# First version of the whole Perceiver-block kernel: cross-attention, grouped-query attention and top-2 expert FFN on hand-synchronised engines under one slot-ordered plan

A Trainium2 kernel in raw Bass, reviewed for correctness before it was run.

## The reference

~~~python
import numpy as np
import jax
import jax.numpy as jnp
def _softmax(x, axis=-1):
    return jax.nn.softmax(x, axis=axis)
def _gelu(x):
    return jax.nn.gelu(x, approximate=True)
def _silu(x):
    return jax.nn.silu(x)
def _sigmoid(x):
    return jax.nn.sigmoid(x)
def _layernorm(x, axis=-1, eps=1e-05):
    m = jnp.mean(x, axis=axis, keepdims=True)
    v = jnp.var(x, axis=axis, keepdims=True)
    return (x - m) / jnp.sqrt(v + eps)
def _scatter_add(tgt, idx, src, axis=0):
    return tgt.at[idx].add(src)
def _segment_sum(src, seg, n):
    return jax.ops.segment_sum(src, seg, n)
kernel_name = 'mk_perceiver_d1_seqx_r8_647c93'
def setup_inputs(seed: int=0):
    np.random.seed(seed)
    _w = jnp.asarray
    def _rec_inputs():
        import jax
        import jax.numpy as jnp
        _rk = jax.random.key(seed)
        x = -0.0003929 + 0.9999 * jax.random.normal(jax.random.fold_in(_rk, 1), (16, 32, 128), jnp.float32)
        _lenS = 32 - jax.random.randint(jax.random.fold_in(_rk, 7), (16,), 0, max(1, 32 // 4) + 1, jnp.int32)
        _lenS2 = 512 - jax.random.randint(jax.random.fold_in(_rk, 8), (16,), 0, max(1, 512 // 4) + 1, jnp.int32)
        _ctx_1024P = jax.random.normal(jax.random.fold_in(_rk, 11), (16, 16, 128), jnp.float32)
        _ctx_1024c = jax.random.dirichlet(jax.random.fold_in(_rk, 511), 0.3 * jnp.ones((16,), jnp.float32), (16, 512))
        _ctx_1024t = jnp.einsum('bsk,bkd->bsd', _ctx_1024c, _ctx_1024P)
        _ctx_1024t = _ctx_1024t * jax.lax.rsqrt(jnp.mean(jnp.square(_ctx_1024t)) + 1e-12) * 0.953939
        ctx_1024 = -3.05549e-07 + 0.0199987 * (_ctx_1024t + 0.3 * jax.random.normal(jax.random.fold_in(_rk, 611), (16, 512, 128), jnp.float32))
        return (x, ctx_1024)
    x, ctx_1024 = _rec_inputs()
    def _L0_xattn_setup():
        import jax, jax.numpy as jnp
        import numpy as np
        E, T, H, F = (8, 256, 128, 512)
        key = jax.random.key(seed)
        k1, k2, k3 = jax.random.split(key, 3)
        x = jax.random.normal(k1, (E, T, H), dtype=jnp.float32)
        w1 = jax.random.normal(k2, (E, F, H), dtype=jnp.float32) * 0.02
        w2 = jax.random.normal(k3, (E, F, H), dtype=jnp.float32) * 0.02
        return {'x': x, 'w1': w1, 'w2': w2}
    _L0_xattn_all = _L0_xattn_setup()
    _L0_xattn_in = {k: v for k, v in _L0_xattn_all.items() if k in ()}
    del _L0_xattn_all
    def _L0_attn_setup():
        import jax, jax.numpy as jnp
        import numpy as np
        import math
        D = 128
        H = 16
        HD = D // H
        NKV = H // 4
        SPARSE_K = 64
        TEMP = 1.0
        EPS = 1e-08
        def rmsnorm(x, w):
            return x * jax.lax.rsqrt(jnp.mean(x * x, axis=-1, keepdims=True) + EPS) * w
        def alibi_bias(n_head, T):
            slopes = 2.0 ** (-(jnp.arange(n_head, dtype=jnp.float32) / (n_head - 1) * 8.0))
            pos = jnp.arange(T)
            dist = jnp.abs(pos[:, None] - pos[None, :]).astype(jnp.float32)
            return -slopes[:, None, None] * dist[None, :, :]
        key = jax.random.key(seed)
        ks = jax.random.split(key, 8)
        B, T = (1, 256)
        s = 0.02
        return {'x': jax.random.normal(ks[0], (B, T, D), dtype=jnp.float32), 'wq': jax.random.normal(ks[1], (D, H * HD), dtype=jnp.float32) * s, 'bq': jnp.zeros((H * HD,), dtype=jnp.float32), 'wkv': jax.random.normal(ks[2], (D, 2 * NKV * HD), dtype=jnp.float32) * s, 'bkv': jnp.zeros((2 * NKV * HD,), dtype=jnp.float32), 'wo': jax.random.normal(ks[3], (H * HD, D), dtype=jnp.float32) * s, 'bo': jnp.zeros((D,), dtype=jnp.float32), 'qn_w': jnp.ones((HD,), dtype=jnp.float32), 'kn_w': jnp.ones((HD,), dtype=jnp.float32)}
    _L0_attn_all = _L0_attn_setup()
    _L0_attn_in = {k: v for k, v in _L0_attn_all.items() if k in ('wq', 'bq', 'wkv', 'bkv', 'wo', 'bo', 'qn_w', 'kn_w')}
    del _L0_attn_all
    def _L0_ffn_setup():
        import jax, jax.numpy as jnp
        import numpy as np
        E, K = (8, 2)
        DM, DE = (128, 352)
        B, S = (1, 256)
        EPS = 1e-06
        def _rmsnorm(x, w):
            var = jnp.mean(jnp.square(x), axis=-1, keepdims=True)
            return x * jax.lax.rsqrt(var + EPS) * w
        key = jax.random.key(seed)
        kx, kg, k1, k2, k3 = jax.random.split(key, 5)
        def kaiming_uniform(k, shape, fan_in):
            bound = 1.0 / np.sqrt(fan_in)
            return jax.random.uniform(k, shape, jnp.float32, -bound, bound)
        return {'x': jax.random.normal(kx, (B, S, DM), jnp.float32), 'gate_w': kaiming_uniform(kg, (E, DM), DM), 'rms_w': jnp.ones((DM,), jnp.float32), 'W1': kaiming_uniform(k1, (E, DE, DM), DE * DM), 'W2': kaiming_uniform(k2, (E, DE, DM), DE * DM), 'W3': kaiming_uniform(k3, (E, DM, DE), DM * DE)}
    _L0_ffn_all = _L0_ffn_setup()
    _L0_ffn_in = {k: v for k, v in _L0_ffn_all.items() if k in ('gate_w', 'rms_w', 'W1', 'W2', 'W3')}
    del _L0_ffn_all
    return {'x': x, 'ctx_1024': ctx_1024, 'L0_attn_wq': _L0_attn_in['wq'], 'L0_attn_bq': _L0_attn_in['bq'], 'L0_attn_wkv': _L0_attn_in['wkv'], 'L0_attn_bkv': _L0_attn_in['bkv'], 'L0_attn_wo': _L0_attn_in['wo'], 'L0_attn_bo': _L0_attn_in['bo'], 'L0_attn_qn_w': _L0_attn_in['qn_w'], 'L0_attn_kn_w': _L0_attn_in['kn_w'], 'L0_ffn_gate_w': _L0_ffn_in['gate_w'], 'L0_ffn_rms_w': _L0_ffn_in['rms_w'], 'L0_ffn_W1': _L0_ffn_in['W1'], 'L0_ffn_W2': _L0_ffn_in['W2'], 'L0_ffn_W3': _L0_ffn_in['W3']}
def reference(x, ctx_1024, L0_attn_wq, L0_attn_bq, L0_attn_wkv, L0_attn_bkv, L0_attn_wo, L0_attn_bo, L0_attn_qn_w, L0_attn_kn_w, L0_ffn_gate_w, L0_ffn_rms_w, L0_ffn_W1, L0_ffn_W2, L0_ffn_W3):
    import jax
    import jax.numpy as jnp
    def _L0_xattn_ref(x, w1, w2):
        import jax, jax.numpy as jnp
        import numpy as np
        E, T, H, F = (8, 256, 128, 512)
        h = jnp.einsum('eth,efh->etf', x, w1)
        a = jax.nn.gelu(h, approximate=True)
        return jnp.einsum('etf,efh->eth', a, w2)
    def _L0_attn_ref(x, wq, bq, wkv, bkv, wo, bo, qn_w, kn_w):
        import jax, jax.numpy as jnp
        import numpy as np
        import math
        D = 128
        H = 16
        HD = D // H
        NKV = H // 4
        SPARSE_K = 64
        TEMP = 1.0
        EPS = 1e-08
        def rmsnorm(x, w):
            return x * jax.lax.rsqrt(jnp.mean(x * x, axis=-1, keepdims=True) + EPS) * w
        def alibi_bias(n_head, T):
            slopes = 2.0 ** (-(jnp.arange(n_head, dtype=jnp.float32) / (n_head - 1) * 8.0))
            pos = jnp.arange(T)
            dist = jnp.abs(pos[:, None] - pos[None, :]).astype(jnp.float32)
            return -slopes[:, None, None] * dist[None, :, :]
        B, T, C = x.shape
        scale = 1.0 / math.sqrt(HD)
        q = (x @ wq + bq).reshape(B, T, H, HD).transpose(0, 2, 1, 3)
        kv = (x @ wkv + bkv).reshape(B, T, 2, NKV, HD)
        k = kv[:, :, 0].transpose(0, 2, 1, 3)
        v = kv[:, :, 1].transpose(0, 2, 1, 3)
        q = rmsnorm(q, qn_w)
        k = rmsnorm(k, kn_w)
        rep = H // NKV
        k = jnp.repeat(k, rep, axis=1)
        v = jnp.repeat(v, rep, axis=1)
        bias = alibi_bias(H, T)
        causal = jnp.triu(jnp.ones((T, T), dtype=bool), 1)
        pre = jnp.einsum('bhqd,bhkd->bhqk', q, k) * scale + bias[None]
        pre = jnp.where(causal, -jnp.inf, pre)
        kk = min(SPARSE_K, T)
        _, topk_idx = jax.lax.top_k(pre, kk)
        bi = jnp.arange(B)[:, None, None, None]
        hi = jnp.arange(H)[None, :, None, None]
        ti = jnp.arange(T)[None, None, :, None]
        sparse_mask = jnp.zeros((B, H, T, T), dtype=bool).at[bi, hi, ti, topk_idx].set(True)
        att = jnp.einsum('bhqd,bhkd->bhqk', q, k) * scale + bias[None]
        att = jnp.where(causal[None, None] | ~sparse_mask, -jnp.inf, att)
        att = jax.nn.softmax(att, axis=-1)
        y = jnp.einsum('bhqk,bhkd->bhqd', att, v)
        y = y.transpose(0, 2, 1, 3).reshape(B, T, C)
        return y @ wo + bo
    def _L0_ffn_ref(x, gate_w, rms_w, W1, W2, W3):
        import jax, jax.numpy as jnp
        import numpy as np
        E, K = (8, 2)
        DM, DE = (128, 352)
        B, S = (1, 256)
        EPS = 1e-06
        def _rmsnorm(x, w):
            var = jnp.mean(jnp.square(x), axis=-1, keepdims=True)
            return x * jax.lax.rsqrt(var + EPS) * w
        y = _rmsnorm(x, rms_w)
        logits = jnp.einsum('bsd,ed->bse', y, gate_w)
        vals, idx = jax.lax.top_k(logits, K)
        w = jax.nn.softmax(vals, axis=-1)
        w_full = jnp.einsum('bsk,bske->bse', w, jax.nn.one_hot(idx, E, dtype=x.dtype))
        up = jnp.einsum('bsd,end->bsen', y, W1)
        gate = jnp.einsum('bsd,end->bsen', y, W2)
        h = jax.nn.silu(up) * gate
        out = jnp.einsum('bsen,emn->bsem', h, W3)
        comb = jnp.einsum('bsem,bse->bsm', out, w_full)
        return x + comb
    x = x + _L0_xattn_ref(_layernorm(x, axis=-1), ctx_1024, ctx_1024)
    x = x + _L0_attn_ref(_layernorm(x, axis=-1), L0_attn_wq, L0_attn_bq, L0_attn_wkv, L0_attn_bkv, L0_attn_wo, L0_attn_bo, L0_attn_qn_w, L0_attn_kn_w)
    x = x + _L0_ffn_ref(_layernorm(x, axis=-1), L0_ffn_gate_w, L0_ffn_rms_w, L0_ffn_W1, L0_ffn_W2, L0_ffn_W3)
    return x
_drawn_inputs = setup_inputs
def setup_inputs(seed=0):
    import zlib
    import numpy as np
    out = dict(_drawn_inputs(seed))
    spreads = {'L0_attn_bq': (0.0, 2.0),
     'L0_attn_bkv': (0.0, 0.407),
     'L0_attn_bo': (0.0, 0.1),
     'L0_attn_qn_w': (1.0, 0.6),
     'L0_attn_kn_w': (1.0, 0.6),
     'L0_ffn_rms_w': (1.0, 0.6)}
    factors = {'L0_attn_wq': 40.051,
     'L0_ffn_gate_w': 42.173,
     'L0_ffn_W1': 39.613,
     'L0_ffn_W2': 39.323,
     'L0_ffn_W3': 39.203,
     'L0_attn_wkv': 2.77}
    for name, (base, spread) in spreads.items():
        noise = np.random.default_rng([zlib.crc32(name.encode()), seed]).standard_normal(out[name].shape)
        drawn = base * np.exp(spread * noise) if base else spread * noise
        out[name] = jnp.asarray(drawn.astype(out[name].dtype))
    for name, factor in factors.items():
        out[name] = (out[name] * factor).astype(out[name].dtype)
    return out
~~~

## The kernel

A first version; none has passed the check yet.

The kernel runs the full block for 512 tokens as four 128-token tiles, staggered four slots apart, with every compute engine walking the same sorted `plan`. Attention is laid out so that one masked matmul gives all scores of a tile and mask columns in `v_all` give the softmax sums. Expert weights are split into float32r high and low parts for three-product matmuls, and the routing weight is applied on GpSimd before the down projection. Freed context buffers are reused for `w3_sb` and `w_bcast`, and PSUM bank reuse is derived from the plan in `FREED_BY`.

~~~python
from contextlib import ExitStack
import concourse.bass as bass
from concourse import mybir
F32 = mybir.dt.float32
F32R = mybir.dt.float32r
U32 = mybir.dt.uint32
ALU = mybir.AluOpType
ACT = mybir.ActivationFunctionType
AX_X = mybir.AxisListType.X
P = 128
LN_EPS, QK_EPS, RMS_EPS = 1e-5, 1e-8, 1e-6
GELU_CUBIC = 0.044715
GELU_SCALE = 0.7978845608028654
STAGE_SLOT = {
    "norm_x": 0, "latents_t": 1, "cross_scores": 2, "gelu_t": 3, "cross_out": 4,
    "norm_1": 5, "qkv": 6, "head_norm": 8, "scores": 8, "probs": 9, "values": 10, "project": 11,
    "norm_2": 12, "tokens_t": 13, "route": 14, "weights_t": 15,
}
SLOT_STRIDE = 4
FFN_START = 20
FFN_PER_SLOT = 3
SPLIT_START = 16
SPLITS_PER_SLOT = 3
RING = 4
SPLIT = 2
def bass_perceiver_block(nc, x, ctx_rows, ctx_cols, wqkv, bqkv, head_w, wo, bo, gate_w, rms_w, w12_d, w3,
                         ident, score_bias, batch_head_mask, value_mask, expert_ids, out):
    N, D = x.shape
    NB, S = ctx_cols.shape[1], ctx_cols.shape[2]
    T = N // NB
    BT = P // T
    NT = N // P
    SC = S // P
    NKV = value_mask.shape[1]
    KV = wqkv.shape[1] - D >> 1
    HD = KV // NKV
    QK = D + KV
    E = gate_w.shape[1]
    CHUNKS = w12_d.shape[2] // P
    DE = w12_d.shape[2] // E
    HALF = 2 * P
    TPH = HALF // P
    HALVES = N // HALF
    YW = KV + NKV
    plan = [(STAGE_SLOT[s] + SLOT_STRIDE * q, q, n, s) for q in range(NT) for n, s in enumerate(STAGE_SLOT)]
    for i in range(HALVES * CHUNKS):
        first = FFN_START + i // FFN_PER_SLOT
        plan.append((max(first, STAGE_SLOT["weights_t"] + 1 + SLOT_STRIDE * (TPH * (i // CHUNKS + 1) - 1)), NT, i, "expert"))
    for i in range(CHUNKS // SPLIT):
        plan.append((SPLIT_START + i // SPLITS_PER_SLOT, NT + 1, i, "split"))
    plan = [(s, n if s in ("expert", "split") else q) for _, q, n, s in sorted(plan)]
    BANKS = [
        {"cross_scores": "act_done", "scores": "pre_done"},
        {"gelu_t": "actT_done", "probs": "probsT_done", "weights_t": "w_bcast_done"},
        {"latents_t": "xnT0_done", "norm_1": "xn1T_rep_done", "tokens_t": "yT_hi_done"},
        {"cross_out": "x1_done", "qkv": "v_biased", "values": "y_heads_done", "project": "x2_done",
         "route": "logits_copied"},
    ]
    FREED_BY = {}
    for bank in BANKS:
        users = [(stage, q) for stage, q in plan if stage in bank]
        for (before, q0), user in zip(users, users[1:]):
            FREED_BY[user] = bank[before], (2 if before == "weights_t" else 1) * (q0 + 1)
    with ExitStack() as stack:
        def sb(name, shape, dt=F32):
            return stack.enter_context(nc.sbuf_tensor(name, shape, dt))
        def pb(name):
            return stack.enter_context(nc.psum_tensor(name, [P, 512], F32))
        def sem(name):
            return stack.enter_context(nc.semaphore(name))
        x_sb = sb("x_sb", [P, NT, D])
        ctx_r = sb("ctx_r", [P, NB, SC, D])
        ctx_c = sb("ctx_c", [P, NB, S])
        wqkv_sb = sb("wqkv_sb", [P, QK + KV])
        bqkv_sb = sb("bqkv_sb", [P, QK + KV])
        head_sb = sb("head_sb", [P, QK])
        wo_sb = sb("wo_sb", [P, D])
        bo_sb = sb("bo_sb", [P, D])
        gate_sb = sb("gate_sb", [P, E])
        rms_sb = sb("rms_sb", [P, D])
        w12 = sb("w12", [P, RING, 2, SPLIT * P])
        w_bcast = ctx_c[:, 0:E, :]
        w3_sb = ctx_r[:, 0:2 * BT, :, :].rearrange("p b c d -> p (b c) d")[:, 0:CHUNKS, :]
        ident_sb = sb("ident_sb", [P, P])
        bias_sb = sb("bias_sb", [P, NKV, T])
        bh_mask = sb("bh_mask", [P, BT * NKV])
        v_mask = sb("v_mask", [P, NKV])
        ids_sb = sb("ids_sb", [P, E])
        w12_hi = sb("w12_hi", [P, 2, CHUNKS * P], F32R)
        w12_lo = sb("w12_lo", [P, 2, CHUNKS * P], F32R)
        stats = sb("stats", [P, 3, NT, 6])
        mean_var = sb("mean_var", [P, 3, NT, 2])
        var_eps = sb("var_eps", [P, 3, NT])
        rstd = sb("rstd", [P, 3, NT])
        minus_half = sb("minus_half", [P, D // HD + NKV])
        xn = sb("xn", [P, 3, NT, D])
        xnT = sb("xnT", [P, 3, NT, P])
        xn1T_rep = sb("xn1T_rep", [P, 2, BT, NKV, T])
        gelu_rows = sb("gelu_rows", [P, 2, S])
        actT = sb("actT", [P, 2, SC, P])
        x1 = sb("x1", [P, NT, D])
        qk = sb("qk", [P, NT, QK])
        qk_sq = sb("qk_sq", [P, 2, QK])
        qk_ms = sb("qk_ms", [P, NT, QK // HD])
        qk_rs = sb("qk_rs", [P, NT, QK // HD])
        v_biased = sb("v_biased", [P, 2, BT, KV])
        v_all = sb("v_all", [P, NT, BT, YW])
        qkT = sb("qkT", [P, NT, QK])
        k_blocks = sb("k_blocks", [P, 2, BT * NKV, T])
        pre = sb("pre", [P, 2, BT * NKV, T])
        row_max = sb("row_max", [P, NT, BT * NKV])
        probs = sb("probs", [P, 2, BT * NKV, T])
        probsT = sb("probsT", [P, 2, BT, P])
        inv_sum = sb("inv_sum", [P, NT, BT, NKV])
        y_heads = sb("y_heads", [P, NT, BT, KV])
        yT_heads = sb("yT_heads", [P, NT, P])
        x1b = sb("x1b", [P, NT, D])
        x2 = sb("x2", [P, NT, D])
        rms = sb("rms", [P, NT, 4])
        y_tok = sb("y_tok", [P, NT, D])
        yT = sb("yT", [P, N])
        yT_hi = sb("yT_hi", [P, N], F32R)
        yT_lo = sb("yT_lo", [P, N], F32R)
        resid = sb("resid", [P, NT, D])
        top = sb("top", [P, NT, 8])
        top_id = sb("top_id", [P, NT, 8], U32)
        top_idf = sb("top_idf", [P, NT, 2])
        pick = sb("pick", [P, 5, NT])
        diff, ratio, denom, p_first, p_second = (pick[:, k, :] for k in range(5))
        w_first = sb("w_first", [P, NT, E])
        w_second = sb("w_second", [P, NT, E])
        w_full = sb("w_full", [P, NT, E])
        logit_sb = sb("logit_sb", [P, NT, E])
        ffn_t = sb("ffn_t", [P, 2, HALF])
        ffn_u = sb("ffn_u", [P, 2, HALF])
        ffn_v = sb("ffn_v", [P, 3, HALF])
        ffn_h = sb("ffn_h", [P, 3, HALF])
        combT = sb("combT", [P, HALVES, HALF])
        row_ps = pb("row_ps")
        wide_ps = pb("wide_ps")
        small_ps = pb("small_ps")
        outs_ps = pb("outs_ps")
        expert_ps = [pb(f"expert_ps{i}") for i in range(3)]
        comb_ps = pb("comb_ps")
        names = """x_in consts_in attn_in ffn_small_in w3_in
            minus_half_set
            stats0_done stats1_done stats2_done mean0_done mean1_done mean2_done var0_done var1_done var2_done
            rstd0_done rstd1_done rstd2_done xn0_done xn1_done xn2_done xnT0_ps xnT1_ps xnT0_done xnT1_done xn1T_rep_done
            h_done sq_done cubic_done th_done act_done actT_ps actT_done cross_done x1_done
            x1b_done head_w_done sums_set qkv_done qk_done qk_sq_done qk_sum_done qk_ms_done qk_rs_done
            v_biased v_done qk_scaled qk_ready qkT_done k_blocks_done s_done pre_done max_done centred_done
            probs_done probsT_ps probsT_done y_done inv_done y_heads_done yT_heads_done o_done x2_done
            rms_steps rms_done y_tok_done resid_done yT_ps yT_done yT_hi_done yT_lo_done
            logits_done logits_copied top_done top_id_done top_idf_done diff_done exp_done denom_done
            p1_done p2_done w_first_done w_second_done w_full_done w_ps w_bcast_done
            w_hi_done w_lo_done gates_ps tanh_done u_done expert_read h_piece_done down_done
            combT_done out_ps out_ready stored""".split()
        s = {n: sem(n) for n in names}
        w12_in = [sem(f"w12_in{n}") for n in range(RING)]
        ctx_in = [sem(f"ctx_in{q}") for q in range(NT)]
        block = stack.enter_context(nc.Block())
        def batches(q):
            return slice(BT * q, BT * q + BT)
        def tile(q):
            return slice(P * q, P * q + P)
        def half(h):
            return slice(HALF * h, HALF * h + HALF)
        def experts_of(c):
            at, found = 0, []
            while at < P:
                e = (c * P + at) // DE
                n = min((e + 1) * DE - c * P, P) - at
                n = min(n, {0: P, 64: 64}.get(at, 32))
                found.append((e, at, n))
                at += n
            return found
        PIECES = []
        for i in range(HALVES * CHUNKS):
            PIECES.append((PIECES[-1] if PIECES else 0) + len(experts_of(i % CHUNKS)))
        @block.sync
        def _(sp):
            sp.dma_start(x_sb[:], x.rearrange("(q p) d -> p q d", p=P)).then_inc(s["x_in"], 16)
            sp.dma_start(ident_sb[:], ident).then_inc(s["consts_in"], 16)
            for q in range(NT):
                sp.dma_start(ctx_c[:, batches(q), :], ctx_cols[:, batches(q), :]).then_inc(ctx_in[q], 16)
                sp.dma_start(ctx_r[:, batches(q), :, :], ctx_rows[:, batches(q), :, :]).then_inc(ctx_in[q], 16)
                if q == 0:
                    sp.dma_start(wqkv_sb[:], wqkv).then_inc(s["attn_in"], 16)
                    sp.dma_start(bqkv_sb[:], bqkv.partition_broadcast(P)).then_inc(s["attn_in"], 16)
                    sp.dma_start(head_sb[:], head_w.partition_broadcast(P)).then_inc(s["attn_in"], 16)
                    sp.dma_start(wo_sb[:], wo).then_inc(s["attn_in"], 16)
                    sp.dma_start(bo_sb[:], bo.partition_broadcast(P)).then_inc(s["attn_in"], 16)
                    sp.dma_start(bias_sb[:], score_bias).then_inc(s["attn_in"], 16)
                    sp.dma_start(bh_mask[:], batch_head_mask).then_inc(s["attn_in"], 16)
                    sp.dma_start(v_mask[:], value_mask).then_inc(s["attn_in"], 16)
                    sp.dma_start(gate_sb[:], gate_w).then_inc(s["ffn_small_in"], 16)
                    sp.dma_start(rms_sb[:], rms_w.partition_broadcast(P)).then_inc(s["ffn_small_in"], 16)
                    sp.dma_start(ids_sb[:], expert_ids.partition_broadcast(P)).then_inc(s["ffn_small_in"], 16)
            for n in range(CHUNKS // SPLIT):
                if n >= RING:
                    sp.wait_ge(s["w_lo_done"], n - RING + 1)
                sp.dma_start(w12[:, n % RING, :, :], w12_d[:, :, n * SPLIT * P:(n + 1) * SPLIT * P]).then_inc(w12_in[n % RING], 16)
                if n == RING - 1:
                    sp.wait_ge(s["cross_done"], 2)
                    sp.dma_start(w3_sb, w3).then_inc(s["w3_in"], 16)
            out_v = out.rearrange("(q p) d -> q p d", p=P)
            for q in range(NT):
                sp.wait_ge(s["out_ready"], q + 1)
                sp.dma_start(out_v[q], resid[:, q, :]).then_inc(s["stored"], 16)
            sp.wait_ge(s["stored"], 16 * NT)
        ATTN_IN, FFN_SMALL_IN = 16 * 8, 16 * 3
        @block.tensor
        def _(pe):
            pe.wait_ge(s["consts_in"], 16)
            def bank_free(stage, q):
                if (stage, q) in FREED_BY:
                    signal, count = FREED_BY[stage, q]
                    pe.wait_ge(s[signal], count)
            def transpose_rows(q, src, src_ready, done, stage):
                pe.wait_ge(src_ready, q + 1)
                bank_free(stage, q)
                pe.transpose(small_ps[:, 0:P], src, ident_sb[:]).then_inc(done, 1)
            def down(i):
                h, c = divmod(i, CHUNKS)
                pe.wait_ge(s["h_piece_done"], PIECES[i])
                if i == 0:
                    pe.wait_ge(s["w3_in"], 16)
                if c == 0 and h:
                    pe.wait_ge(s["combT_done"], h)
                pe.matmul(comb_ps[:, 0:HALF], w3_sb[:, c, :], ffn_h[:, i % 3, :],
                          start=(c == 0), stop=(c == CHUNKS - 1)).then_inc(s["down_done"], 1)
            for stage, q in plan:
                if stage == "latents_t":
                    transpose_rows(q, xn[:, 0, q, :], s["xn0_done"], s["xnT0_ps"], stage)
                elif stage == "cross_scores":
                    pe.wait_ge(s["xnT0_done"], q + 1)
                    pe.wait_ge(ctx_in[q], 32)
                    bank_free(stage, q)
                    for j in range(BT):
                        mm = pe.matmul(row_ps[T * j:T * j + T, 0:S], xnT[:, 0, q, T * j:T * j + T],
                                       ctx_c[:, BT * q + j, :], start=True, stop=True)
                    mm.then_inc(s["h_done"], 1)
                elif stage == "gelu_t":
                    pe.wait_ge(s["act_done"], q + 1)
                    bank_free(stage, q)
                    for c in range(SC):
                        mm = pe.transpose(wide_ps[:, c * P:c * P + P], gelu_rows[:, q % 2, c * P:c * P + P], ident_sb[:])
                    mm.then_inc(s["actT_ps"], 1)
                elif stage == "cross_out":
                    pe.wait_ge(s["actT_done"], q + 1)
                    bank_free(stage, q)
                    for c in range(SC):
                        for j in range(BT):
                            mm = pe.matmul(outs_ps[T * j:T * j + T, 0:D], actT[:, q % 2, c, T * j:T * j + T],
                                           ctx_r[:, BT * q + j, c, :], start=(c == 0), stop=(c == SC - 1),
                                           skip_group_check=True)
                    mm.then_inc(s["cross_done"], 1)
                elif stage == "norm_1":
                    transpose_rows(q, xn[:, 1, q, :], s["xn1_done"], s["xnT1_ps"], stage)
                elif stage == "qkv":
                    pe.wait_ge(s["xnT1_done"], q + 1)
                    pe.wait_ge(s["attn_in"], ATTN_IN)
                    bank_free(stage, q)
                    pe.matmul(outs_ps[:, 0:QK], xnT[:, 1, q, :], wqkv_sb[:, 0:QK], start=True, stop=True)
                    pe.wait_ge(s["xn1T_rep_done"], q + 1)
                    for j in range(BT):
                        rows = xn1T_rep[:, q % 2, j, :, :].rearrange("p g t -> p (g t)")
                        mm = pe.matmul(outs_ps[:, QK + KV * j:QK + KV * j + KV], rows, wqkv_sb[:, QK:QK + KV],
                                       start=True, stop=True)
                    mm.then_inc(s["qkv_done"], 1)
                elif stage == "scores":
                    pe.wait_ge(s["k_blocks_done"], q + 1)
                    bank_free(stage, q)
                    pe.matmul(row_ps[:, :], qkT[:, q, 0:D], k_blocks[:, q % 2, :, :].rearrange("p a t -> p (a t)"),
                              start=True, stop=True).then_inc(s["s_done"], 1)
                elif stage == "probs":
                    pe.wait_ge(s["probs_done"], q + 1)
                    bank_free(stage, q)
                    for j in range(BT):
                        rows = probs[:, q % 2, NKV * j:NKV * j + NKV, :].rearrange("p a t -> p (a t)")
                        mm = pe.transpose(wide_ps[:, P * j:P * j + P], rows, ident_sb[:])
                    mm.then_inc(s["probsT_ps"], 1)
                elif stage == "values":
                    pe.wait_ge(s["probsT_done"], q + 1)
                    pe.wait_ge(s["v_done"], q + 1)
                    bank_free(stage, q)
                    for j in range(BT):
                        mm = pe.matmul(outs_ps[:, YW * j:YW * j + YW], probsT[:, q % 2, j, :], v_all[:, q, j, :],
                                       start=True, stop=True)
                    mm.then_inc(s["y_done"], 1)
                elif stage == "project":
                    pe.wait_ge(s["yT_heads_done"], q + 1)
                    bank_free(stage, q)
                    pe.matmul(outs_ps[:, 0:D], yT_heads[:, q, :], wo_sb[:], start=True, stop=True).then_inc(s["o_done"], 1)
                elif stage == "tokens_t":
                    transpose_rows(q, y_tok[:, q, :], s["y_tok_done"], s["yT_ps"], stage)
                elif stage == "route":
                    pe.wait_ge(s["yT_done"], q + 1)
                    pe.wait_ge(s["ffn_small_in"], FFN_SMALL_IN)
                    bank_free(stage, q)
                    pe.matmul(outs_ps[:, 0:E], yT[:, tile(q)], gate_sb[:], start=True, stop=True).then_inc(s["logits_done"], 1)
                elif stage == "weights_t":
                    pe.wait_ge(s["w_full_done"], q + 1)
                    for part in range(2):
                        if part == 0:
                            bank_free(stage, q)
                        else:
                            pe.wait_ge(s["w_bcast_done"], 2 * q + 1)
                        for k in range(E // 2):
                            e = part * (E // 2) + k
                            mm = pe.matmul(wide_ps[:, P * k:P * k + P], w_full[:, q, e:e + 1].broadcast_to([P, P]),
                                           ident_sb[:], start=True, stop=True)
                        mm.then_inc(s["w_ps"], 1)
                elif stage == "expert":
                    i = q
                    h, c = divmod(i, CHUNKS)
                    if c == 0:
                        pe.wait_ge(s["yT_hi_done"], TPH * (h + 1))
                        pe.wait_ge(s["yT_lo_done"], TPH * (h + 1))
                    if h == 0:
                        pe.wait_ge(s["w_lo_done"], c // SPLIT + 1)
                    if i >= 3:
                        pe.wait_ge(s["expert_read"], i - 2)
                    cols = slice(c * P, c * P + P)
                    for k in range(2):
                        o = expert_ps[i % 3][:, HALF * k:HALF * k + HALF]
                        pe.matmul(o, w12_hi[:, k, cols], yT_hi[:, half(h)], start=True, stop=False)
                        pe.matmul(o, w12_hi[:, k, cols], yT_lo[:, half(h)], start=False, stop=False)
                        mm = pe.matmul(o, w12_lo[:, k, cols], yT_hi[:, half(h)], start=False, stop=True)
                    mm.then_inc(s["gates_ps"], 1)
                    if i >= 2:
                        down(i - 2)
            for i in range(HALVES * CHUNKS - 2, HALVES * CHUNKS):
                down(i)
            for q in range(NT):
                pe.wait_ge(s["combT_done"], q // TPH + 1)
                bank = expert_ps[q % 3]
                if q >= 3:
                    pe.wait_ge(s["out_ready"], q - 2)
                else:
                    pe.wait_ge(s["expert_read"], HALVES * CHUNKS)
                pe.transpose(bank[:, 0:P], combT[:, q // TPH, P * (q % TPH):P * (q % TPH) + P],
                             ident_sb[:]).then_inc(s["out_ps"], 1)
        @block.scalar
        def _(act):
            for stage, q in plan:
                if stage == "latents_t":
                    act.wait_ge(s["xnT0_ps"], q + 1)
                    act.activation(xnT[:, 0, q, :], small_ps[:, 0:P], ACT.Copy).then_inc(s["xnT0_done"], 1)
                elif stage == "cross_scores":
                    act.wait_ge(s["h_done"], q + 1)
                    if q >= 2:
                        act.wait_ge(s["actT_ps"], q - 1)
                    act.activation(gelu_rows[:, q % 2, :], row_ps[:, :], ACT.Square).then_inc(s["sq_done"], 1)
                    act.wait_ge(s["cubic_done"], q + 1)
                    act.activation(gelu_rows[:, q % 2, :], gelu_rows[:, q % 2, :], ACT.Tanh,
                                   scale=GELU_SCALE * GELU_CUBIC).then_inc(s["th_done"], 1)
                elif stage == "gelu_t":
                    act.wait_ge(s["actT_ps"], q + 1)
                    if q >= 2:
                        act.wait_ge(s["cross_done"], q - 1)
                    act.activation(actT[:, q % 2, :, :].rearrange("p c t -> p (c t)"), wide_ps[:, :],
                                   ACT.Copy).then_inc(s["actT_done"], 1)
                elif stage == "norm_1":
                    act.wait_ge(s["xnT1_ps"], q + 1)
                    act.activation(xnT[:, 1, q, :], small_ps[:, 0:P], ACT.Copy).then_inc(s["xnT1_done"], 1)
                    if q >= 2:
                        act.wait_ge(s["qkv_done"], q - 1)
                    act.activation(xn1T_rep[:, q % 2, :, :, :],
                                   small_ps[:, 0:P].rearrange("p (b t) -> p b t", t=T).unsqueeze(2).broadcast_to([P, BT, NKV, T]),
                                   ACT.Copy).then_inc(s["xn1T_rep_done"], 1)
                elif stage == "scores":
                    act.wait_ge(s["centred_done"], q + 1)
                    if q >= 2:
                        act.wait_ge(s["probsT_ps"], q - 1)
                    act.activation(probs[:, q % 2, :, :], pre[:, q % 2, :, :], ACT.Exp).then_inc(s["probs_done"], 1)
                elif stage == "probs":
                    act.wait_ge(s["probsT_ps"], q + 1)
                    if q >= 2:
                        act.wait_ge(s["y_done"], q - 1)
                    act.activation(probsT[:, q % 2, :, :].rearrange("p c t -> p (c t)"), wide_ps[:, :],
                                   ACT.Copy).then_inc(s["probsT_done"], 1)
                elif stage == "tokens_t":
                    act.wait_ge(s["yT_ps"], q + 1)
                    act.activation(yT[:, tile(q)], small_ps[:, 0:P], ACT.Copy).then_inc(s["yT_done"], 1)
                    act.activation(yT_hi[:, tile(q)], small_ps[:, 0:P], ACT.Copy).then_inc(s["yT_hi_done"], 1)
                elif stage == "route":
                    act.wait_ge(s["diff_done"], q + 1)
                    act.activation(ratio[:, q:q + 1], diff[:, q:q + 1], ACT.Exp).then_inc(s["exp_done"], 1)
                elif stage == "weights_t":
                    for part in range(2):
                        e = part * (E // 2)
                        act.wait_ge(s["w_ps"], 2 * q + part + 1)
                        act.wait_ge(s["h_done"], 2)
                        act.activation(w_bcast[:, e:e + E // 2, tile(q)],
                                       wide_ps[:, :].rearrange("p (e t) -> p e t", t=P), ACT.Copy,
                                       scale=0.5).then_inc(s["w_bcast_done"], 1)
                elif stage == "split":
                    cols = slice(q * SPLIT * P, (q + 1) * SPLIT * P)
                    act.wait_ge(w12_in[q % RING], 16 * (q // RING + 1))
                    act.activation(w12_hi[:, :, cols], w12[:, q % RING, :, :], ACT.Copy).then_inc(s["w_hi_done"], 1)
                elif stage == "expert":
                    i = q
                    act.wait_ge(s["gates_ps"], i + 1)
                    if i >= 2:
                        act.wait_ge(s["u_done"], i - 1)
                    act.activation(ffn_t[:, i % 2, :], expert_ps[i % 3][:, 0:HALF], ACT.Tanh,
                                   scale=0.5).then_inc(s["tanh_done"], 1)
                    h, c = divmod(i, CHUNKS)
                    if h and c == 1:
                        act.wait_ge(s["down_done"], CHUNKS * h)
                        act.activation(combT[:, h - 1, :], comb_ps[:, 0:HALF], ACT.Copy).then_inc(s["combT_done"], 1)
            act.wait_ge(s["down_done"], CHUNKS * HALVES)
            act.activation(combT[:, HALVES - 1, :], comb_ps[:, 0:HALF], ACT.Copy).then_inc(s["combT_done"], 1)
        @block.gpsimd
        def _(pool):
            pieces = 0
            pool.memset(minus_half[:], -0.5).then_inc(s["minus_half_set"], 1)
            pool.wait_ge(s["minus_half_set"], 1)
            def rsqrt_var(k, q):
                pool.wait_ge(s[f"var{k}_done"], q + 1)
                pool.tensor_tensor(rstd[:, k, q:q + 1], var_eps[:, k, q:q + 1], minus_half[:, 0:1],
                                   ALU.pow).then_inc(s[f"rstd{k}_done"], 1)
            for stage, q in plan:
                if stage == "norm_x":
                    rsqrt_var(0, q)
                elif stage == "cross_out":
                    rsqrt_var(1, q)
                    pool.wait_ge(s["x1_done"], q + 1)
                    pool.wait_ge(s["attn_in"], ATTN_IN)
                    pool.tensor_tensor(x1b[:, q, :], x1[:, q, :], bo_sb[:], ALU.add).then_inc(s["x1b_done"], 1)
                elif stage == "qkv":
                    pool.wait_ge(s["qk_ms_done"], q + 1)
                    pool.tensor_tensor(qk_rs[:, q, :], qk_ms[:, q, :], minus_half[:, 0:QK // HD],
                                       ALU.pow).then_inc(s["qk_rs_done"], 1)
                elif stage == "project":
                    rsqrt_var(2, q)
                    r, v, m = rstd[:, 2, q:q + 1], mean_var[:, 2, q, 1:2], [rms[:, q, k:k + 1] for k in range(4)]
                    pool.wait_ge(s["rstd2_done"], q + 1)
                    pool.tensor_tensor(m[0], r, r, ALU.mult).then_inc(s["rms_steps"], 1)
                    pool.wait_ge(s["rms_steps"], 3 * q + 1)
                    pool.tensor_tensor(m[1], m[0], v, ALU.mult).then_inc(s["rms_steps"], 1)
                    pool.wait_ge(s["rms_steps"], 3 * q + 2)
                    pool.tensor_scalar(m[2], m[1], RMS_EPS, None, ALU.add).then_inc(s["rms_steps"], 1)
                    pool.wait_ge(s["rms_steps"], 3 * q + 3)
                    pool.tensor_tensor(m[3], m[2], minus_half[:, 0:1], ALU.pow).then_inc(s["rms_done"], 1)
                elif stage == "norm_2":
                    pool.wait_ge(s["xn2_done"], q + 1)
                    pool.tensor_tensor(resid[:, q, :], x2[:, q, :], xn[:, 2, q, :], ALU.add).then_inc(s["resid_done"], 1)
                elif stage == "tokens_t":
                    pool.wait_ge(s["yT_hi_done"], q + 1)
                    pool.tensor_tensor(yT_lo[:, tile(q)], yT[:, tile(q)], yT_hi[:, tile(q)].bitcast(F32),
                                       ALU.subtract).then_inc(s["yT_lo_done"], 1)
                elif stage == "split":
                    cols = slice(q * SPLIT * P, (q + 1) * SPLIT * P)
                    pool.wait_ge(s["w_hi_done"], q + 1)
                    pool.tensor_tensor(w12_lo[:, :, cols], w12[:, q % RING, :, :], w12_hi[:, :, cols].bitcast(F32),
                                       ALU.subtract).then_inc(s["w_lo_done"], 1)
                elif stage == "expert":
                    i = q
                    h, c = divmod(i, CHUNKS)
                    pool.wait_ge(s["expert_read"], i + 1)
                    if c == 0:
                        pool.wait_ge(s["w_bcast_done"], 2 * TPH * (h + 1))
                    if i >= 3:
                        pool.wait_ge(s["down_done"], i - 2)
                    for e, at, n in experts_of(c):
                        rows = slice(at, at + n)
                        pool.tensor_tensor(ffn_h[rows, i % 3, :], ffn_v[rows, i % 3, :],
                                           w_bcast[rows, e, half(h)], ALU.mult).then_inc(s["h_piece_done"], 1)
                        pieces += 1
                        if n < P:
                            pool.wait_ge(s["h_piece_done"], pieces)
        @block.vector
        def _(dve):
            def row_stats(k, q, src):
                dve.bn_stats(stats[:, k, q, :], src).then_inc(s[f"stats{k}_done"], 1)
                dve.wait_ge(s[f"stats{k}_done"], q + 1)
                dve.bn_aggr(mean_var[:, k, q, :], stats[:, k, q, :]).then_inc(s[f"mean{k}_done"], 1)
                dve.wait_ge(s[f"mean{k}_done"], q + 1)
                dve.tensor_scalar(var_eps[:, k, q:q + 1], mean_var[:, k, q, 1:2], LN_EPS, None,
                                  ALU.add).then_inc(s[f"var{k}_done"], 1)
            def normalise(k, q, src):
                dve.wait_ge(s[f"rstd{k}_done"], q + 1)
                dve.tensor_scalar(xn[:, k, q, :], src, mean_var[:, k, q, 0:1], rstd[:, k, q:q + 1],
                                  ALU.subtract, ALU.mult).then_inc(s[f"xn{k}_done"], 1)
            dve.wait_ge(s["x_in"], 16)
            for stage, q in plan:
                if stage == "norm_x":
                    row_stats(0, q, x_sb[:, q, :])
                elif stage == "latents_t":
                    normalise(0, q, x_sb[:, q, :])
                elif stage == "cross_scores":
                    dve.wait_ge(s["sq_done"], q + 1)
                    dve.scalar_tensor_tensor(out=gelu_rows[:, q % 2, :], in0=gelu_rows[:, q % 2, :], scalar=1.0 / GELU_CUBIC,
                                             in1=row_ps[:, :], op0=ALU.add, op1=ALU.mult).then_inc(s["cubic_done"], 1)
                elif stage == "gelu_t":
                    dve.wait_ge(s["th_done"], q + 1)
                    dve.scalar_tensor_tensor(out=gelu_rows[:, q % 2, :], in0=gelu_rows[:, q % 2, :], scalar=1.0,
                                             in1=row_ps[:, :], op0=ALU.add,
                                             op1=ALU.mult).then_inc(s["act_done"], 1)
                elif stage == "cross_out":
                    dve.wait_ge(s["cross_done"], q + 1)
                    dve.scalar_tensor_tensor(out=x1[:, q, :], in0=outs_ps[:, 0:D], scalar=0.5, in1=x_sb[:, q, :],
                                             op0=ALU.mult, op1=ALU.add).then_inc(s["x1_done"], 1)
                    dve.wait_ge(s["x1_done"], q + 1)
                    row_stats(1, q, x1[:, q, :])
                elif stage == "norm_1":
                    normalise(1, q, x1[:, q, :])
                elif stage == "qkv":
                    if q == 0:
                        dve.wait_ge(s["attn_in"], ATTN_IN)
                        dve.tensor_scalar(head_sb[:, 0:D], head_sb[:, 0:D], float(HD) ** -0.5, None,
                                          ALU.mult).then_inc(s["head_w_done"], 1)
                        dve.tensor_copy(v_all[:, :, :, KV:YW].rearrange("p q b g -> p (q b) g"),
                                        v_mask[:].unsqueeze(1).broadcast_to([P, NT * BT, NKV])).then_inc(s["sums_set"], 1)
                    dve.wait_ge(s["qkv_done"], q + 1)
                    dve.tensor_tensor(qk[:, q, :], outs_ps[:, 0:QK], bqkv_sb[:, 0:QK], ALU.add).then_inc(s["qk_done"], 1)
                    if q >= 2:
                        dve.wait_ge(s["v_done"], q - 1)
                    dve.tensor_tensor(v_biased[:, q % 2, :, :],
                                      outs_ps[:, QK:QK + BT * KV].rearrange("p (b v) -> p b v", v=KV),
                                      bqkv_sb[:, QK:QK + KV].unsqueeze(1).broadcast_to([P, BT, KV]),
                                      ALU.add).then_inc(s["v_biased"], 1)
                    dve.wait_ge(s["qk_done"], q + 1)
                    dve.tensor_tensor(qk_sq[:, q % 2, :], qk[:, q, :], qk[:, q, :], ALU.mult).then_inc(s["qk_sq_done"], 1)
                    dve.wait_ge(s["qk_sq_done"], q + 1)
                    dve.tensor_reduce(qk_ms[:, q, :], qk_sq[:, q % 2, :].rearrange("p (h d) -> p h d", d=HD),
                                      AX_X, ALU.add).then_inc(s["qk_sum_done"], 1)
                    dve.wait_ge(s["qk_sum_done"], q + 1)
                    dve.tensor_scalar(qk_ms[:, q, :], qk_ms[:, q, :], 1.0 / HD, QK_EPS, ALU.mult,
                                      ALU.add).then_inc(s["qk_ms_done"], 1)
                    dve.wait_ge(s["v_biased"], q + 1)
                    dve.wait_ge(s["sums_set"], 1)
                    dve.tensor_tensor(v_all[:, q, :, 0:KV].rearrange("p b (g d) -> p b g d", g=NKV),
                                      v_biased[:, q % 2, :, :].rearrange("p b (g d) -> p b g d", g=NKV),
                                      v_mask[:].unsqueeze(1).unsqueeze(3).broadcast_to([P, BT, NKV, HD]),
                                      ALU.mult).then_inc(s["v_done"], 1)
                elif stage == "head_norm":
                    dve.wait_ge(s["qk_rs_done"], q + 1)
                    dve.wait_ge(s["head_w_done"], 1)
                    heads = qk[:, q, :].rearrange("p (h d) -> p h d", d=HD)
                    dve.tensor_tensor(heads, heads, qk_rs[:, q, :].unsqueeze(2).broadcast_to([P, QK // HD, HD]),
                                      ALU.mult).then_inc(s["qk_scaled"], 1)
                    dve.wait_ge(s["qk_scaled"], q + 1)
                    dve.tensor_tensor(qk[:, q, :], qk[:, q, :], head_sb[:], ALU.mult).then_inc(s["qk_ready"], 1)
                    dve.wait_ge(s["qk_ready"], q + 1)
                    dve.transpose(qkT[:, q, :], qk[:, q, :]).then_inc(s["qkT_done"], 1)
                    dve.wait_ge(s["qkT_done"], q + 1)
                    if q >= 2:
                        dve.wait_ge(s["s_done"], q - 1)
                    dve.tensor_tensor(k_blocks[:, q % 2, :, :],
                                      qkT[:, q, D:QK].unsqueeze(1).broadcast_to([P, BT * NKV, T]),
                                      bh_mask[:].unsqueeze(2).broadcast_to([P, BT * NKV, T]),
                                      ALU.mult).then_inc(s["k_blocks_done"], 1)
                elif stage == "scores":
                    dve.wait_ge(s["s_done"], q + 1)
                    if q >= 2:
                        dve.wait_ge(s["probs_done"], q - 1)
                    flat = pre[:, q % 2, :, :].rearrange("p (b g) t -> p b (g t)", g=NKV)
                    dve.tensor_tensor(flat, row_ps[:, :].rearrange("p (b n) -> p b n", b=BT),
                                      bias_sb[:].rearrange("p g t -> p (g t)").unsqueeze(1).broadcast_to([P, BT, NKV * T]),
                                      ALU.add).then_inc(s["pre_done"], 1)
                    dve.wait_ge(s["pre_done"], q + 1)
                    dve.tensor_reduce(row_max[:, q, :], pre[:, q % 2, :, :], AX_X, ALU.max).then_inc(s["max_done"], 1)
                    dve.wait_ge(s["max_done"], q + 1)
                    dve.tensor_tensor(pre[:, q % 2, :, :], pre[:, q % 2, :, :],
                                      row_max[:, q, :].unsqueeze(2).broadcast_to([P, BT * NKV, T]),
                                      ALU.subtract).then_inc(s["centred_done"], 1)
                elif stage == "values":
                    y = outs_ps[:, 0:BT * YW].rearrange("p (b n) -> p b n", n=YW)
                    dve.wait_ge(s["y_done"], q + 1)
                    dve.reciprocal(inv_sum[:, q, :, :], y[:, :, KV:YW]).then_inc(s["inv_done"], 1)
                    dve.wait_ge(s["inv_done"], q + 1)
                    dve.tensor_tensor(y_heads[:, q, :, :].rearrange("p b (g d) -> p b g d", g=NKV),
                                      y[:, :, 0:KV].rearrange("p b (g d) -> p b g d", g=NKV),
                                      inv_sum[:, q, :, :].unsqueeze(3).broadcast_to([P, BT, NKV, HD]),
                                      ALU.mult).then_inc(s["y_heads_done"], 1)
                    dve.wait_ge(s["y_heads_done"], q + 1)
                    dve.transpose(yT_heads[:, q, :], y_heads[:, q, :, :].rearrange("p b v -> p (b v)")).then_inc(s["yT_heads_done"], 1)
                elif stage == "project":
                    dve.wait_ge(s["o_done"], q + 1)
                    dve.wait_ge(s["x1b_done"], q + 1)
                    dve.tensor_tensor(x2[:, q, :], outs_ps[:, 0:D], x1b[:, q, :], ALU.add).then_inc(s["x2_done"], 1)
                    dve.wait_ge(s["x2_done"], q + 1)
                    row_stats(2, q, x2[:, q, :])
                elif stage == "norm_2":
                    normalise(2, q, x2[:, q, :])
                    dve.wait_ge(s["xn2_done"], q + 1)
                    dve.wait_ge(s["rms_done"], q + 1)
                    dve.wait_ge(s["ffn_small_in"], FFN_SMALL_IN)
                    dve.scalar_tensor_tensor(out=y_tok[:, q, :], in0=xn[:, 2, q, :], scalar=rms[:, q, 3:4],
                                             in1=rms_sb[:], op0=ALU.mult, op1=ALU.mult).then_inc(s["y_tok_done"], 1)
                elif stage == "route":
                    one = slice(q, q + 1)
                    dve.wait_ge(s["logits_done"], q + 1)
                    dve.tensor_copy(logit_sb[:, q, :], outs_ps[:, 0:E]).then_inc(s["logits_copied"], 1)
                    dve.wait_ge(s["logits_copied"], q + 1)
                    dve.max(top[:, q, :], logit_sb[:, q, :]).then_inc(s["top_done"], 1)
                    dve.wait_ge(s["top_done"], q + 1)
                    dve.tensor_tensor(diff[:, one], top[:, q, 1:2], top[:, q, 0:1], ALU.subtract).then_inc(s["diff_done"], 1)
                    dve.max_index(top_id[:, q, :], top[:, q, :], logit_sb[:, q, :]).then_inc(s["top_id_done"], 1)
                    dve.wait_ge(s["top_id_done"], q + 1)
                    dve.tensor_copy(top_idf[:, q, :], top_id[:, q, 0:2]).then_inc(s["top_idf_done"], 1)
                    dve.wait_ge(s["exp_done"], q + 1)
                    dve.tensor_scalar(denom[:, one], ratio[:, one], 1.0, None, ALU.add).then_inc(s["denom_done"], 1)
                    dve.wait_ge(s["denom_done"], q + 1)
                    dve.reciprocal(p_first[:, one], denom[:, one]).then_inc(s["p1_done"], 1)
                    dve.wait_ge(s["p1_done"], q + 1)
                    dve.tensor_tensor(p_second[:, one], ratio[:, one], p_first[:, one], ALU.mult).then_inc(s["p2_done"], 1)
                    dve.wait_ge(s["top_idf_done"], q + 1)
                    dve.tensor_scalar(w_first[:, q, :], ids_sb[:], top_idf[:, q, 0:1], p_first[:, one],
                                      ALU.is_equal, ALU.mult).then_inc(s["w_first_done"], 1)
                    dve.wait_ge(s["p2_done"], q + 1)
                    dve.tensor_scalar(w_second[:, q, :], ids_sb[:], top_idf[:, q, 1:2], p_second[:, one],
                                      ALU.is_equal, ALU.mult).then_inc(s["w_second_done"], 1)
                    dve.wait_ge(s["w_first_done"], q + 1)
                    dve.wait_ge(s["w_second_done"], q + 1)
                    dve.tensor_tensor(w_full[:, q, :], w_first[:, q, :], w_second[:, q, :], ALU.add).then_inc(s["w_full_done"], 1)
                elif stage == "expert":
                    i = q
                    up, gate = expert_ps[i % 3][:, 0:HALF], expert_ps[i % 3][:, HALF:2 * HALF]
                    dve.wait_ge(s["tanh_done"], i + 1)
                    dve.scalar_tensor_tensor(out=ffn_u[:, i % 2, :], in0=ffn_t[:, i % 2, :], scalar=1.0, in1=up,
                                             op0=ALU.add, op1=ALU.mult).then_inc(s["u_done"], 1)
                    dve.wait_ge(s["u_done"], i + 1)
                    if i >= 3:
                        dve.wait_ge(s["h_piece_done"], PIECES[i - 3])
                    dve.tensor_tensor(ffn_v[:, i % 3, :], ffn_u[:, i % 2, :], gate, ALU.mult).then_inc(s["expert_read"], 1)
            for q in range(NT):
                dve.wait_ge(s["out_ps"], q + 1)
                dve.wait_ge(s["resid_done"], q + 1)
                dve.tensor_tensor(resid[:, q, :], resid[:, q, :], expert_ps[q % 3][:, 0:P], ALU.add).then_inc(s["out_ready"], 1)
def kernel(x, ctx_1024, L0_attn_wq, L0_attn_bq, L0_attn_wkv, L0_attn_bkv, L0_attn_wo, L0_attn_bo,
           L0_attn_qn_w, L0_attn_kn_w, L0_ffn_gate_w, L0_ffn_rms_w, L0_ffn_W1, L0_ffn_W2, L0_ffn_W3):
    import numpy as np
    import concourse.bacc as bacc
    from concourse.bass_utils import run_bass_kernel_spmd
    x, ctx = np.asarray(x), np.asarray(ctx_1024)
    NB, T, D = x.shape
    S = ctx.shape[1]
    HD = L0_attn_qn_w.shape[0]
    H = D // HD
    KV = L0_attn_wkv.shape[1] // 2
    NKV = KV // HD
    REP = H // NKV
    E, DE = L0_ffn_W1.shape[:2]
    BT = P // T
    f32 = np.float32
    def grouped(a):
        a = np.asarray(a)
        return a.reshape(a.shape[:-1] + (NKV, REP, HD)).swapaxes(-3, -2).reshape(a.shape)
    part = np.arange(P)
    slopes = (2.0 ** (-(np.arange(H, dtype=f32) / f32(H - 1) * f32(8.0)))).astype(f32)
    head = np.arange(NKV)[None, :] * REP + (part // T)[:, None]
    dist = ((part % T)[:, None] - np.arange(T)[None, :])[:, None, :]
    score_bias = np.where(dist < 0, f32(-1e30), -slopes[head][:, :, None] * np.abs(dist).astype(f32)).astype(f32)
    batch_head_mask = ((part // HD)[:, None] == np.arange(BT * NKV)[None, :]).astype(f32)
    value_mask = ((part // T)[:, None] == np.arange(NKV)[None, :]).astype(f32)
    arrays = {
        "x": x.reshape(NB * T, D),
        "ctx_rows": ctx.reshape(NB, S // P, P, D).transpose(2, 0, 1, 3),
        "ctx_cols": ctx.transpose(2, 0, 1),
        "wqkv": np.concatenate([grouped(L0_attn_wq), np.asarray(L0_attn_wkv)], axis=1),
        "bqkv": np.concatenate([grouped(L0_attn_bq), np.asarray(L0_attn_bkv)]),
        "head_w": np.concatenate([np.tile(np.asarray(L0_attn_qn_w), H), np.tile(np.asarray(L0_attn_kn_w), NKV)]),
        "wo": np.ascontiguousarray(grouped(np.asarray(L0_attn_wo).T).T),
        "bo": np.asarray(L0_attn_bo),
        "gate_w": np.asarray(L0_ffn_gate_w).T,
        "rms_w": np.asarray(L0_ffn_rms_w),
        "w12": np.stack([np.asarray(w).reshape(E * DE, D).T for w in (L0_ffn_W1, L0_ffn_W2)], axis=1),
        "w3": np.asarray(L0_ffn_W3).transpose(0, 2, 1).reshape(E * DE // P, P, D).transpose(1, 0, 2),
        "ident": np.eye(P, dtype=f32),
        "score_bias": score_bias,
        "batch_head_mask": batch_head_mask,
        "value_mask": value_mask,
        "expert_ids": np.arange(E, dtype=f32),
    }
    arrays = {f"in_{n}": np.ascontiguousarray(a) for n, a in arrays.items()}
    nc = bacc.Bacc("TRN2", target_bir_lowering=False, num_devices=1)
    args = [nc.dram_tensor(n, a.shape, F32, kind="ExternalInput").ap() for n, a in arrays.items()]
    args.append(nc.dram_tensor("out_0", (NB * T, D), F32, kind="ExternalOutput").ap())
    bass_perceiver_block(nc, *args)
    r = run_bass_kernel_spmd(nc, [arrays], core_ids=[0])
    return r.results[0]["out_0"].reshape(NB, T, D)
~~~

## The check

The check is the build for the chip, then a run in the instruction-level simulator with its race detector on. The run must end, and the outputs must be finite and agree with the reference within bounds. The ways it can end:

A. it passes
B. a data race: two accesses to the same memory (SBUF, PSUM or DRAM) that nothing orders, a PSUM bank conflict among them
C. a semaphore race: a wait that different increments can meet, or an increment or clear that is not ordered with a wait and can change what the wait sees
D. deadlock or hang: instructions wait on each other for ever, whether the build finds the cycle, the simulator stops, or the run times out
E. NaN or inf turns up in an output or on the way
F. wrong values: finite, but they differ from the reference by more than the check allows
G. a read of memory that was never written or still holds another tile's data, or an access out of bounds
H. the build refuses the kernel: no space, an operand or instruction that the hardware rules do not allow, or a check of the builder such as low-precision accumulation
I. the chip stops the program with an error

## The review, before the run

Sizes: N=512, T=32, BT=NT=SC=4, QK=160, KV=32, YW=36, E=8, DE=352, CHUNKS=22, HALF=256, HALVES=2.

**Space.** The SBUF tensors sum to about 211,824 bytes per partition. The largest are `ctx_r` and `ctx_c` at 32,768 each and `w12_hi` and `w12_lo` at 22,528 each. The Trainium skill's SBUF page gives roughly 208 KiB usable, so about 1 KB remains. PSUM uses exactly eight banks. There are 106 semaphores. It fits, but the SBUF margin is thin.

**Deadlock.** All compute engines follow one order, so each wait must be met by an earlier or the same plan entry.
- `row_ps`: `scores` 0 (slot 8) needs `act_done`≥2 from `gelu_t` 1 (slot 7). `scores` 2 (slot 16) needs `act_done`≥4 from slot 15.
- `outs_ps` in slot 14 runs route 0, values 1, qkv 2. Each is freed by the DVE read of the one before.
- `weights_t` 1 and 3 sit in slots 19 and 27. Experts 0 and 22 start in slots 20 and 28, so `w_bcast_done` 4 and 8 are reachable.
- At expert 23, ACT waits for `down_done`≥22. PE issues `down(21)` right after expert 23's gates, and `down(22)` then waits for `combT_done`≥1. There is no cycle.
- The sync queue waits for `cross_done`≥2 before `w3`, which depends on nothing later.

**Aliases.** `w_bcast` covers `ctx_c` batches 0–7 and is written after `act.wait_ge(s["h_done"], 2)`. `w3_sb` lies in `ctx_r` batches 0–7 and is loaded after `cross_done`≥2. Both cover every earlier reader.

**PSUM banks.** In `row_ps`, ACT reads, then DVE (`sq_done`), then DVE again (`th_done`), then PE (`act_done`). An expert bank goes PE, ACT, DVE, with `expert_read`≥i−2 before reuse. `weights_t` part 1 waits for `2 * q + 1`. The closing transposes wait for all 44 reads, or for `out_ready`.

**Accumulation.** `cross_out` opens four groups in one bank, but in four quadrants. By the skill's PSUM page, a start clears bits only in the quadrants it writes. Up and gate share a bank, but the first group closes before the second opens.

**Double buffers.** `gelu_rows`, `actT`, `xn1T_rep`, `k_blocks`, `pre`, `probs`, `probsT` and `v_biased` each wait for the q−2 reader. `ffn_h` waits for `down_done`≥i−2. `ffn_v` waits for `PIECES[i - 3]`. `ffn_t` waits for `u_done`≥i−1. `ffn_u` relies on `u_done` of trip i+1 following trip i's read in DVE order.

**Completion order.** `v_biased` frees a bank that the `qk` add also read, and `yT_hi_done` stands for `yT` as well. Both need in-order completion on one engine, which holds for these FIFO engines.

**DMA counts.** `attn_in` is 8×16, `ffn_small_in` 3×16 and `ctx_in` 2×16. Each is waited in full. `w12_in` has one semaphore per ring slot, and refill follows `w_lo_done`.

**Layout.** The 32×32 block transpose gives `qkT[(j,g,d), (r,t)]`. `bh_mask` selects (j,g), so scores come out as (r,t) by (j,g,tk), matching `head = g*REP + r`. The transposed `probs` have rows (g,tk), matching `v_all`. The second block transpose gives (r,g,d) rows, matching the grouped `wo`.

**Expert pieces.** Chunk 2 splits 96+32, chunk 5 splits 64+64, and chunk 8 splits 32+32+64. Every row is written and the start partitions suit the lengths.

**Numerics.** top_k of 64 over 32 keys keeps every key. Both tanh forms and their 0.5 factors agree with gelu and silu. RMS uses var·rstd² because the normalised mean is zero. The residual is x2 + LN + comb, as in the reference. Masked scores near −1e30 give exp 0, and each sum is at least 1. Routing logits stay in plain fp32.

**Uninitialised reads.** None found. `xnT` plane 2 is never read, and the sum columns of `v_all` are set for all q.

Least trust: what the builder accepts. That covers the SBUF margin of about 1 KB, `ALU.pow` on GpSimd, the matmul output starting at partition 96, and the zero-stride stationary operand.

Chances: A 65%, B 8%, C 2%, D 3%, E 1%, F 6%, G 2%, H 12%, I 1%.

Forecast: A

## The result

The version passed the check.

## Why

Nothing above leaves a part out, so the pass covers the whole kernel; the reasons and the slips below are traced in the code and not run.

**Order of work.** Every compute engine walks the same sorted `plan`, and `FREED_BY` derives from it the waits between the stages that share one of the four `BANKS`. In `row_ps` the users run `cross_scores` 0, 1, `scores` 0, `cross_scores` 2, `scores` 1, `cross_scores` 3, `scores` 2, 3. The wait before `scores` 0 is `act_done`≥2, which is reached in slot 7, one slot earlier. Waits of this kind point backwards in the plan.

**The second half's accumulator.** ACT empties `comb_ps` at `if h and c == 1:`, which is expert 23. It waits for `down_done`≥22, and PE issues `down(21)` right after the gates of 23. With `c == 3` ACT would first need the gates of expert 25. PE issues those after `down(22)`, and `down(22)` waits for `combT_done`≥1 from ACT. That would be a deadlock.

**Two fills of `wide_ps` per tile.** `weights_t` fills the bank twice. `pe.wait_ge(s["w_bcast_done"], 2 * q + 1)` separates the second fill from ACT's copy of the first. `(2 if before == "weights_t" else 1) * (q0 + 1)` makes the next user wait for both copies. With a factor of 1, `gelu_t` 3, which follows `weights_t` 0 in slot 15, would wait for 1 where 2 is needed. PE could then write under ACT's read.

**Reused context memory.** `w3_sb` takes 22 blocks of `ctx_r`, which reach into batch 5, so tile 1 still reads part of them. `sp.wait_ge(s["cross_done"], 2)` covers both tiles. A count of 1 would leave the load unordered with `cross_out` 1. `w_bcast` uses `ctx_c` batches 0–7. By plan order ACT has already waited for `h_done`≥4 at `cross_scores` 3 in slot 14, before `weights_t` 0 in slot 15. Its own wait for 2 is therefore a second guard.

**Open accumulation groups.** `cross_out` keeps four groups open in one bank, each on 32 partitions of its own. The Trainium skill's PSUM page says that a first matmul clears the written bits of the quadrants it writes, across the whole bank. Four open groups side by side on the same partitions would wipe each other's bits. The experts' two groups share a bank and partitions, but the first closes before the second starts.

**Triple buffers.** Pool waits for `down_done`≥i−2, meaning `down(i - 3)` has finished, before it rewrites `ffn_h`. DVE waits for `PIECES[i - 3]` before it rewrites `ffn_v`. Chunks 2, 5, 8, 13, 16 and 19 straddle two experts, and 8 and 19 are cut in three by the start-partition limit, so one half takes 30 pieces, not 22. Counting chunks in place of pieces would release buffers early.

**Values.** `grouped` puts the repeat index outermost, so the 32×32 block transpose yields rows by (batch, group, dim). `bh_mask` and `v_mask` then pick the right blocks. The factor 0.5 of gelu sits in `x1`, and that of silu in the scale of `w_bcast`.

**What the build settles.** The tensors total 211,824 bytes per partition and were accepted, as were `ALU.pow` on GpSimd, the broadcast stationary operand and outputs at partition 96.

**Not settled.** The size of the numerical error, how close the two top experts come to a tie with a rival, and which waits are redundant are not shown.

## On a chip

The pass does not show the timing. It also leaves open the places in the code where a later instruction's semaphore stands for an earlier one on the same engine, such as `yT_hi_done` for `yT`. The skill's PSUM page calls the ScalarE and VectorE queues strict FIFO, but nothing shown measures these cases on a chip.

## The review in hindsight

The forecast was right. The step that decided it was checking waits against plan slots with real numbers. Examples are the users of `row_ps` and `outs_ps`, the counts 4 and 8 of `w_bcast_done`, and expert 23 with `down(21)`. That answered the deadlock and bank-reuse suspicions it looked at.

The byte sum of 211,824 and the semaphore count of 106 both recount correctly. The 12% kept for a build refusal was fair, because acceptance of the zero-stride stationary operand and `ALU.pow` on GpSimd could not be read from the code.

One remark can be added. The review names `act.wait_ge(s["h_done"], 2)` as the guard of the `w_bcast` writes, and that count does cover the readers. ACT had already waited for 4 by plan order, so the line is a second guard.

## What to carry to other kernels

When several engines walk one shared schedule, sort it by hand and check that each wait is met by an entry that comes earlier or by the same entry. When a stage fills a bank or signals more than once per trip, check that the count of every later wait is reckoned in signals, not in trips. Before accepting memory reuse, list which earlier trips read the reused bytes and compare that with the count waited for. For accumulation groups open at once in one PSUM bank that each begin with `start=True`, check that each has its own 32-partition quadrant.
